# Fold the start-up block (constants, node rows, edge lists, sentinel rows) into the first projection pass

A Trainium2 kernel in raw Bass, reviewed for correctness before it was run.

## The reference

~~~python
import numpy as np
import jax
import jax.numpy as jnp
def _softmax(x, axis=-1):
    return jax.nn.softmax(x, axis=axis)
def _gelu(x):
    return jax.nn.gelu(x, approximate=True)
def _silu(x):
    return jax.nn.silu(x)
def _sigmoid(x):
    return jax.nn.sigmoid(x)
def _layernorm(x, axis=-1, eps=1e-05):
    m = jnp.mean(x, axis=axis, keepdims=True)
    v = jnp.var(x, axis=axis, keepdims=True)
    return (x - m) / jnp.sqrt(v + eps)
def _scatter_add(tgt, idx, src, axis=0):
    return tgt.at[idx].add(src)
def _segment_sum(src, seg, n):
    return jax.ops.segment_sum(src, seg, n)
kernel_name = 'mk_gnn_preln_d2_gnn_r16_1deaf7'
def setup_inputs(seed: int=0):
    np.random.seed(seed)
    _w = jnp.asarray
    def _rec_inputs():
        import jax
        import jax.numpy as jnp
        _gk = jax.random.key(seed)
        x = -0.0002117 + 1 * jax.random.normal(jax.random.fold_in(_gk, 1), (6250, 256), jnp.float32)
        src = jax.random.randint(jax.random.fold_in(_gk, 2), (100000,), 0, 6250, jnp.int32)
        dst = jax.random.randint(jax.random.fold_in(_gk, 3), (100000,), 0, 6250, jnp.int32)
        _o = jnp.argsort(dst, stable=True)
        src = src[_o]
        dst = dst[_o]
        return (x, src, dst)
    x, src, dst = _rec_inputs()
    def _L0_gnn_setup():
        import jax, jax.numpy as jnp
        import numpy as np
        N = 6250
        E = 50000
        EMB = 256
        HID = 256
        EPS = 1e-05
        def _pool_max(h, edge_src, edge_dst):
            pooled = jax.ops.segment_max(h[edge_src], edge_dst, num_segments=N)
            cnt = jax.ops.segment_sum(jnp.ones((edge_dst.shape[0],), h.dtype), edge_dst, num_segments=N)
            return jnp.where((cnt > 0)[:, None], pooled, jnp.zeros((), h.dtype))
        def _layernorm(x, g, b):
            mu = jnp.mean(x, axis=-1, keepdims=True)
            var = jnp.mean(jnp.square(x - mu), axis=-1, keepdims=True)
            return (x - mu) * jax.lax.rsqrt(var + EPS) * g + b
        key = jax.random.key(seed)
        ks = jax.random.split(key, 12)
        s = 0.05
        return {'embeddings': jax.random.normal(ks[0], (N, EMB), jnp.float32), 'edge_src': jax.random.randint(ks[1], (E,), 0, N, jnp.int32), 'edge_dst': jax.random.randint(ks[2], (E,), 0, N, jnp.int32), 'Wp1': jax.random.normal(ks[3], (HID, EMB), jnp.float32) * s, 'bp1': jnp.zeros((HID,), jnp.float32), 'Wm1': jax.random.normal(ks[4], (HID, EMB + HID), jnp.float32) * s, 'bm1': jnp.zeros((HID,), jnp.float32), 'Wm2': jax.random.normal(ks[5], (HID, 2 * HID), jnp.float32) * s, 'bm2': jnp.zeros((HID,), jnp.float32), 'Wm3': jax.random.normal(ks[6], (HID, 2 * HID), jnp.float32) * s, 'bm3': jnp.zeros((HID,), jnp.float32), 'ln2_g': jnp.ones((HID,), jnp.float32), 'ln2_b': jnp.zeros((HID,), jnp.float32), 'ln3_g': jnp.ones((HID,), jnp.float32), 'ln3_b': jnp.zeros((HID,), jnp.float32)}
    _L0_gnn_all = _L0_gnn_setup()
    _L0_gnn_in = {k: v for k, v in _L0_gnn_all.items() if k in ('Wp1', 'bp1', 'Wm1', 'bm1', 'Wm2', 'bm2', 'Wm3', 'bm3', 'ln2_g', 'ln2_b', 'ln3_g', 'ln3_b')}
    del _L0_gnn_all
    def _L1_gnn_setup():
        import jax, jax.numpy as jnp
        import numpy as np
        N = 1250
        E = 20000
        HID = 256
        HEADS = 8
        HD = HID // HEADS
        key = jax.random.key(seed)
        ks = jax.random.split(key, 12)
        scale = 1.0 / np.sqrt(HID).astype(np.float32)
        def lin_w(k):
            return jax.random.normal(k, (HID, HID), jnp.float32) * scale
        def lin_b(k):
            return jax.random.normal(k, (HID,), jnp.float32) * 0.01
        return {'h': jax.random.normal(ks[0], (N, HID), jnp.float32), 'Wq': lin_w(ks[1]), 'bq': lin_b(ks[2]), 'Wk': lin_w(ks[3]), 'bk': lin_b(ks[4]), 'Wv': lin_w(ks[5]), 'bv': lin_b(ks[6]), 'Wo': lin_w(ks[7]), 'bo': lin_b(ks[8]), 'rows': jax.random.randint(ks[9], (E,), 0, N), 'cols': jax.random.randint(ks[10], (E,), 0, N)}
    _L1_gnn_all = _L1_gnn_setup()
    _L1_gnn_in = {k: v for k, v in _L1_gnn_all.items() if k in ('Wq', 'bq', 'Wk', 'bk', 'Wv', 'bv', 'Wo', 'bo')}
    del _L1_gnn_all
    return {'x': x, 'src': src, 'dst': dst, 'L0_gnn_Wp1': _L0_gnn_in['Wp1'], 'L0_gnn_bp1': _L0_gnn_in['bp1'], 'L0_gnn_Wm1': _L0_gnn_in['Wm1'], 'L0_gnn_bm1': _L0_gnn_in['bm1'], 'L0_gnn_Wm2': _L0_gnn_in['Wm2'], 'L0_gnn_bm2': _L0_gnn_in['bm2'], 'L0_gnn_Wm3': _L0_gnn_in['Wm3'], 'L0_gnn_bm3': _L0_gnn_in['bm3'], 'L0_gnn_ln2_g': _L0_gnn_in['ln2_g'], 'L0_gnn_ln2_b': _L0_gnn_in['ln2_b'], 'L0_gnn_ln3_g': _L0_gnn_in['ln3_g'], 'L0_gnn_ln3_b': _L0_gnn_in['ln3_b'], 'L1_gnn_Wq': _L1_gnn_in['Wq'], 'L1_gnn_bq': _L1_gnn_in['bq'], 'L1_gnn_Wk': _L1_gnn_in['Wk'], 'L1_gnn_bk': _L1_gnn_in['bk'], 'L1_gnn_Wv': _L1_gnn_in['Wv'], 'L1_gnn_bv': _L1_gnn_in['bv'], 'L1_gnn_Wo': _L1_gnn_in['Wo'], 'L1_gnn_bo': _L1_gnn_in['bo']}
def reference(x, src, dst, L0_gnn_Wp1, L0_gnn_bp1, L0_gnn_Wm1, L0_gnn_bm1, L0_gnn_Wm2, L0_gnn_bm2, L0_gnn_Wm3, L0_gnn_bm3, L0_gnn_ln2_g, L0_gnn_ln2_b, L0_gnn_ln3_g, L0_gnn_ln3_b, L1_gnn_Wq, L1_gnn_bq, L1_gnn_Wk, L1_gnn_bk, L1_gnn_Wv, L1_gnn_bv, L1_gnn_Wo, L1_gnn_bo):
    import jax
    import jax.numpy as jnp
    def _L0_gnn_ref(embeddings, edge_src, edge_dst, Wp1, bp1, Wm1, bm1, Wm2, bm2, Wm3, bm3, ln2_g, ln2_b, ln3_g, ln3_b):
        import jax, jax.numpy as jnp
        import numpy as np
        N = 6250
        E = 50000
        EMB = 256
        HID = 256
        EPS = 1e-05
        def _pool_max(h, edge_src, edge_dst):
            pooled = jax.ops.segment_max(h[edge_src], edge_dst, num_segments=N)
            cnt = jax.ops.segment_sum(jnp.ones((edge_dst.shape[0],), h.dtype), edge_dst, num_segments=N)
            return jnp.where((cnt > 0)[:, None], pooled, jnp.zeros((), h.dtype))
        def _layernorm(x, g, b):
            mu = jnp.mean(x, axis=-1, keepdims=True)
            var = jnp.mean(jnp.square(x - mu), axis=-1, keepdims=True)
            return (x - mu) * jax.lax.rsqrt(var + EPS) * g + b
        h1 = jax.nn.relu(embeddings @ Wp1.T + bp1)
        p1 = _pool_max(h1, edge_src, edge_dst)
        x = jax.nn.relu(jnp.concatenate([embeddings, p1], axis=1) @ Wm1.T + bm1)
        p2 = _pool_max(x, edge_src, edge_dst)
        y2 = jax.nn.relu(jnp.concatenate([x, p2], axis=1) @ Wm2.T + bm2)
        x = _layernorm(y2 + x, ln2_g, ln2_b)
        p3 = _pool_max(x, edge_src, edge_dst)
        y3 = jax.nn.relu(jnp.concatenate([x, p3], axis=1) @ Wm3.T + bm3)
        x = _layernorm(y3 + x, ln3_g, ln3_b)
        return x
    def _L1_gnn_ref(h, Wq, bq, Wk, bk, Wv, bv, Wo, bo, rows, cols):
        import jax, jax.numpy as jnp
        import numpy as np
        N = 1250
        E = 20000
        HID = 256
        HEADS = 8
        HD = HID // HEADS
        n = h.shape[0]
        scaling = HD ** (-0.5)
        q = (h @ Wq + bq).reshape(n, HD, HEADS) * scaling
        k = (h @ Wk + bk).reshape(n, HD, HEADS)
        v = (h @ Wv + bv).reshape(n, HD, HEADS)
        s = jnp.einsum('edh,edh->eh', q[rows], k[cols])
        m = jax.ops.segment_max(s, rows, num_segments=n)
        e = jnp.exp(s - m[rows])
        z = jax.ops.segment_sum(e, rows, num_segments=n)
        attn = e / z[rows]
        out = jax.ops.segment_sum(attn[:, None, :] * v[cols], rows, num_segments=n)
        return out.reshape(n, -1) @ Wo + bo
    h = jnp.maximum(_layernorm(x, axis=-1), 0.0)
    x = x + _L0_gnn_ref(h, src, dst, L0_gnn_Wp1, L0_gnn_bp1, L0_gnn_Wm1, L0_gnn_bm1, L0_gnn_Wm2, L0_gnn_bm2, L0_gnn_Wm3, L0_gnn_bm3, L0_gnn_ln2_g, L0_gnn_ln2_b, L0_gnn_ln3_g, L0_gnn_ln3_b)
    h = jnp.maximum(_layernorm(x, axis=-1), 0.0)
    x = x + _L1_gnn_ref(h, L1_gnn_Wq, L1_gnn_bq, L1_gnn_Wk, L1_gnn_bk, L1_gnn_Wv, L1_gnn_bv, L1_gnn_Wo, L1_gnn_bo, src, dst)
    return x
_drawn_inputs = setup_inputs
def setup_inputs(seed=0):
    import zlib
    import numpy as np
    out = dict(_drawn_inputs(seed))
    spreads = {'L0_gnn_bp1': (0.0, 0.1),
     'L0_gnn_bm1': (0.0, 0.1),
     'L0_gnn_bm2': (0.0, 0.1),
     'L0_gnn_bm3': (0.0, 0.1),
     'L0_gnn_ln2_g': (1.0, 0.2),
     'L0_gnn_ln2_b': (0.0, 0.1),
     'L0_gnn_ln3_g': (1.0, 0.2),
     'L0_gnn_ln3_b': (0.0, 0.1)}
    factors = {'L1_gnn_bq': 64.0, 'L1_gnn_bk': 64.0, 'L1_gnn_bv': 8.0, 'L1_gnn_bo': 8.0}
    for name, (base, spread) in spreads.items():
        noise = np.random.default_rng([zlib.crc32(name.encode()), seed]).standard_normal(out[name].shape)
        drawn = base * np.exp(spread * noise) if base else spread * noise
        out[name] = jnp.asarray(drawn.astype(out[name].dtype))
    for name, factor in factors.items():
        out[name] = (out[name] * factor).astype(out[name].dtype)
    return out
~~~

## The kernel before

This version passed the check below.

Parts that the change does not touch are left out, as marked.

~~~python
from contextlib import ExitStack
import concourse.bass as bass
from concourse import mybir
F32, BF16, I32, I16 = mybir.dt.float32, mybir.dt.bfloat16, mybir.dt.int32, mybir.dt.int16
ALU, ACT, AX = mybir.AluOpType, mybir.ActivationFunctionType, mybir.AxisListType
P = 128
D = 256
KC = D // P
HEADS = 8
HD = D // HEADS
EPS = 1e-5
NEG = -1e30
FAR = 1_000_000.0
ACC = D + HEADS
KV = 2 * D
STATE = ACC + HEADS
SLOT = 4
R = 3
UN = 7
J = 9
C = 3
STEPS = J // C
T = 3
UB = 3
W = 1024
COLS = W.bit_length() - 1
LEVELS = COLS + P.bit_length() - 1
NODES = 8192
class Count:
    def __init__(self, sem, start=0):
        self.sem, self.base = sem, start
    def of(self, i, u, per=UN):
# ... lines 33 to 35 left out
class Chain:
    def __init__(self, eng, sem):
        self.eng, self.sem, self.base = eng, sem, 0
    def inc(self, ins):
# ... lines 40 to 42 left out
    def link(self, ins):
        self.eng.wait_ge(self.sem, self.inc(ins))
def staged(eng, steps, un, stages):
    stages = [(delay, stage, rest[0] if rest else steps) for delay, stage, *rest in stages]
    turns = -(-max(delay + count for delay, _, count in stages) // un)
# ... lines 48 to 61 left out
def gnn_kernel(nc, x, src, dst, wp1, bp1, wm1, bm1, wm2, bm2, wm3, bm3, g2, b2, g3, b3,
               wq, bq, wk, bk, wv, bv, wo, bo, out):
    N, E = x.shape[0], src.shape[0]
    NT = -(-N // P)
    NT = -(-NT // UN) * UN
    TAIL = N - (NT - 1) * P
    NB = -(-(-(-E // P)) // J)
    NB = -(-NB // UB) * UB
    CH = NB * J
    LASTE = E - (P - 1) * CH
    EMPTY = P * CH
    PAD = NT * P - 1
    RP = -(-(-(-(E + (SLOT - 1) * N) // SLOT)) // P)
    NBA = -(-(-(-RP // R)) // UB) * UB
    RP = NBA * R
    SL = RP * SLOT
    NOROW = P * RP
    assert 0 < TAIL < P and 0 < LASTE < CH and PAD >= N and UB == T and NBA % T == 0 and NT * P >= N + T
    tab = nc.dram_tensor("tab", [NT * P, D], F32, kind="Internal").ap()
    hist = nc.dram_tensor("hist", [EMPTY + 1, D], F32, kind="Internal").ap()
    kvtab = nc.dram_tensor("kvtab", [NT * P, KV], F32, kind="Internal").ap()
    qtab = nc.dram_tensor("qtab", [NT * P, D], F32, kind="Internal").ap()
    ahist = nc.dram_tensor("ahist", [NOROW + 1, STATE], F32, kind="Internal").ap()
    in_order = nc.dram_tensor("in_order", [P * W, 1], I32, kind="Internal").ap()
    before_row = nc.dram_tensor("before_row", [NT * P, 2], F32, kind="Internal").ap()
# ... lines 87 to 91 left out
    ahist_p = ahist[0:NOROW, :].rearrange("(p j) f -> p j f", p=P)
    def rows(v, n=P):
        return bass.AP(tensor=v.tensor, offset=v.offset, ap=[[0, n], [1, v.shape[0]]])
    with ExitStack() as top:
        def scope():
            return ExitStack()
        names = {}
        def sb(stack, name, shape, dt=F32):
            names[name] = names.get(name, 0) + 1
            return stack.enter_context(nc.sbuf_tensor(f"{name}_{names[name]}", shape, dt))
        def sem(name):
            return top.enter_context(nc.semaphore(name))
        X = sb(top, "X", [P, NT, D])
# ... lines 105 to 128 left out
        trio = top.enter_context(nc.psum_tensor("trio", [P, 3 * 512], F32))
        wide = top.enter_context(nc.psum_tensor("wide", [P, 3 * 512], F32))
        tail = top.enter_context(nc.psum_tensor("tail", [P, 2 * 512], F32))
# ... lines 132 to 154 left out
        chain = Chain(nc.vector, sem("chain"))
        def block():
            return nc.Block()
        def ring(stack, name, width=D):
            return sb(stack, name, [P, UN, width])
        def hold(eng, who, sem, value):
            eng.wait_ge(sem, value)
            eng.sem_inc(s_held[who], 1)
        TURNED = (0, 1, 0, 1, 0, 1, 0)
        PRODUCT = (0, 1, 2, 0, 1, 2, 1)
        def prior(u, ring):
            return next(v for v in range(u - 1, u - UN - 1, -1) if ring[v % UN] == ring[u])
        def ps_T(u):
            return bank[TURNED[u]][:, 0:D]
        def ps_small(u):
            return bank[2 + 2 * PRODUCT[u]][:, 0:D]
        def ps_wide(u):
            return bank[3 + 2 * PRODUCT[u]][:, :]
        ones = sb(top, "ones", [P, P])
        keys_of = {w: nc.dram_tensor(f"keys{w}", [P * w + 2], I32, kind="Internal").ap() for w in (CH, RP)}
        with scope() as st0:
            zrow = sb(st0, "zrow", [1, D + STATE])
            pad2 = sb(st0, "pad2", [1, 2], I32)
            with block() as blk:
                @blk.gpsimd
                def _(g):
                    g.memset(ident[:, :], 0.0).then_inc(s_const, 1)
                    g.memset(ones[:, :], 1.0).then_inc(s_const, 1)
                    g.memset(src_ix[:, :], PAD).then_inc(s_const, 1)
                    g.memset(row_node[:, :], PAD).then_inc(s_const, 1)
                    g.memset(dst_ix[:, :], PAD).then_inc(s_const, 1)
                    g.memset(pad2[:, :], PAD).then_inc(s_const, 1)
                    g.memset(X[:, NT - 1, :], 0.0).then_inc(s_const, 1)
                    g.memset(eps[:, :], EPS).then_inc(s_const, 1)
                    g.memset(zrow[:, :], 0.0).then_inc(s_const, 1)
                    g.wait_ge(s_const, 9)
                    g.memset(zrow[:, D + D:D + ACC], 1.0).then_inc(s_const, 1)
                    g.affine_select(out=ident[:, :], in_=ident[:, :], compare_op=ALU.not_equal, fill=1.0,
                                    base=0, pattern=[[-1, P]], channel_multiplier=1).then_inc(s_const, 1)
                @blk.sync
                def _(sp):
                    for c in counts:
                        sp.sem_inc(c.sem, UN)
                    sp.dma_start(X[:, 0:NT - 1, :], x[0:(NT - 1) * P, :].rearrange("(t p) f -> p t f", p=P)).then_inc(s_load, 16)
                    sp.wait_ge(s_const, 11)
                    full = (P - 1) * CH
                    for dest, v in ((src_ix, src), (dst_ix, dst)):
                        sp.dma_start(dest[0:P - 1, 0:CH], v[0:full].rearrange("(p j) -> p j", j=CH)).then_inc(s_load, 16)
                        sp.dma_start(dest[P - 1:P, 0:LASTE], v[full:E].rearrange("(p j) -> p j", p=1)).then_inc(s_load, 16)
                    sp.dma_start(X[0:TAIL, NT - 1, :], x[(NT - 1) * P:N, :]).then_inc(s_load, 16)
                    sp.dma_start(hist[EMPTY:EMPTY + 1, :], zrow[:, 0:D]).then_inc(s_load, 16)
                    sp.dma_start(ahist[NOROW:NOROW + 1, :], zrow[:, D:D + STATE]).then_inc(s_load, 16)
                    for w, keys in keys_of.items():
                        sp.dma_start(keys[0:1].rearrange("(a b) -> a b", a=1), pad2[:, 0:1]).then_inc(s_load, 16)
                        sp.dma_start(keys[P * w + 1:P * w + 2].rearrange("(a b) -> a b", a=1), pad2[:, 1:2]).then_inc(s_load, 16)
                    sp.wait_ge(s_load, 16 * 12)
            loads = 12
        class Marks:
            def __init__(self, st, order, CH, reset, fix, flag, space, chains):
                self.order, self.CH, self.reset, self.fix, self.flag, self.chains = order, CH, reset, fix, flag, chains
                parts, start = [], 0
                for size in (CH + 2, CH + 2, CH + 1, CH, CH):
                    parts.append(space[:, start:start + size])
                    start += size
                self.near, self.nearf, self.neq, self.jp, self.jpi = parts
                self.near, self.jpi = self.near.bitcast(I32), self.jpi.bitcast(I32)
                self.first_i = sb(st, "first_i", [P, 1], I32)
                self.firstf = sb(st, "firstf", [P, 1])
                self.end = sb(st, "end", [P, chains])
                self.const0 = const_base[0]
                const_base[0] += 2
            def pool(self, g):
                g.iota(self.jpi[:, :], [[1, self.chains], [self.chains, self.CH // self.chains]], base=0, channel_multiplier=0).then_inc(s_const, 1)
                g.iota(self.first_i[:, :], [[0, 1]], base=0, channel_multiplier=self.CH).then_inc(s_const, 1)
            def sync(self, sp):
                CH, keys = self.CH, keys_of[self.CH]
                sp.dma_start(keys[1:P * CH + 1].rearrange("(p j) -> p j", j=CH), self.order[:, 0:CH]).then_inc(s_misc2.sem, 16)
                sp.wait_ge(s_misc2.sem, s_misc2.base + 16)
                sp.dma_start(self.near[:, :], bass.AP(tensor=keys.tensor, offset=keys.offset, ap=[[CH, P], [1, CH + 2]])).then_inc(s_misc2.sem, 16)
            def vector(self, v):
                CH, jp, nearf, neq, end, flag = self.CH, self.jp, self.nearf, self.neq, self.end, self.flag
# ... lines 236 to 259 left out
        def norm_stages(v, a, of_y):
            def stats(i, u):
                at = chain.inc(v.bn_stats(stat[:, u, :], of_y(i, u)))
                yield
                hold(v, "vector", chain.sem, at)
                v.bn_aggr(mv[:, u, :], stat[:, u, :]).then_inc(c_stat.sem, 1)
            def recip(i, u):
                v.wait_ge(c_sd.sem, c_sd.of(i, u))
                tile = bass.ds(i * UN + u, 1)
                at = chain.inc(v.reciprocal(rstd[:, tile], sd[:, u:u + 1]))
                yield
                v.wait_ge(chain.sem, at)
                v.scalar_tensor_tensor(out=nmr[:, tile], in0=mv[:, u, 0:1], scalar=-1.0,
                                       in1=rstd[:, tile], op0=ALU.mult, op1=ALU.mult).then_inc(c_norm.sem, 1)
            def sqrt(i, u):
                a.wait_ge(c_stat.sem, c_stat.of(i, u))
                a.activation(sd[:, u:u + 1], mv[:, u, 1:2], ACT.Sqrt, bias=eps[:, 0:1]).then_inc(c_sd.sem, 1)
            return stats, recip, sqrt
        def project(weights, emit, stores, store_sp, per_out, now, later, begin=None, shuffle=None, scatter=None):
            loaded = s_misc2.base + 16 * len(now)
            with scope() as st, block() as blk:
                h, hT = ring(st, "h"), ring(st, "hT")
                @blk.vector
                def _(v):
                    stats, recip, _ = norm_stages(v, None, lambda i, u: X[:, i * UN + u, :])
                    def finish(i, u):
                        if isinstance(i, int) and i * UN + u == 0:
                            v.wait_ge(s_misc2.sem, loaded)
                            if begin:
                                begin(v)
                        v.wait_ge(c_mm.sem, c_mm.of(i, u))
                        if stores:
                            v.wait_ge(s_st[u].sem, s_st[u].base + i * 16 * stores)
                        if scatter:
                            v.wait_ge(s_put[u], i * 16)
                        yield from emit(v, i, u)
                    stages = [(0, stats), (2, recip), (7, finish)]
                    if shuffle:
                        def first(i, u):
                            v.wait_ge(s_misc2.sem, loaded)
                            shuffle(v)
                            v.sem_inc(s_dve.sem, 1)
                        stages.append((3, first, 1))
                    staged(v, NT, UN, stages)
                @blk.scalar
                def _(a):
                    _, _, sqrt = norm_stages(None, a, None)
                    def relu(i, u):
                        a.wait_ge(c_norm.sem, c_norm.of(i, u))
                        a.wait_ge(c_T.sem, c_T.of(i - 1, u))
                        a.activation(h[:, u, :], X[:, i * UN + u, :], ACT.Relu, bias=nmr[:, bass.ds(i * UN + u, 1)],
                                     scale=rstd[:, bass.ds(i * UN + u, 1)]).then_inc(c_h.sem, 1)
                    def evac(i, u):
                        a.wait_ge(c_T.sem, c_T.of(i, u))
                        a.wait_ge(c_mm.sem, c_mm.of(i - 1, u))
                        a.activation(hT[:, u, :], ps_T(u), ACT.Copy).then_inc(c_hT.sem, 1)
                    staged(a, NT, UN, [(1, sqrt), (3, relu), (5, evac)])
                @blk.tensor
                def _(pe):
                    def turn(i, u):
                        pe.wait_ge(c_h.sem, c_h.of(i, u))
                        pe.wait_ge(c_hT.sem, c_hT.of(i, prior(u, TURNED)))
                        for k in range(KC):
                            t = pe.transpose(ps_T(u)[:, k * P:(k + 1) * P], h[:, u, k * P:(k + 1) * P], ident[:, :])
                        t.then_inc(c_T.sem, 1)
                    def multiply(i, u):
                        pe.wait_ge(c_hT.sem, c_hT.of(i, u))
                        pe.wait_ge(c_out.sem, c_out.of(i, prior(u, PRODUCT)))
                        for w, place in weights:
                            for k in range(KC):
                                m = pe.matmul(place(u), hT[:, u, k * P:(k + 1) * P], w(k), start=(k == 0), stop=(k == KC - 1))
                        m.then_inc(c_mm.sem, 1)
                    pe.wait_ge(s_misc2.sem, loaded)
                    if shuffle:
                        pe.wait_ge(s_dve.sem, s_dve.base + 1)
                    staged(pe, NT, UN, [(4, turn), (6, multiply)])
                if scatter:
                    @blk.gpsimd
                    def _(g):
                        def by_rank(i, u):
                            g.wait_ge(c_out.sem, c_out.of(i, u))
                            scatter(g, i, u)
                        staged(g, NT, UN, [(7, by_rank)])
                        for u in range(UN):
                            g.wait_ge(s_put[u], (NT // UN) * 16)
                if stores:
                    @blk.sync
                    def _(sp):
                        for dest, source in now:
                            sp.dma_start(dest, source).then_inc(s_misc2.sem, 16)
                        for dest, source in later:
                            sp.dma_start(dest, source).then_inc(s_load, 16)
                            load_base[0] += 16
                        def store(i, u):
                            sp.wait_ge(c_out.sem, c_out.of(i, u))
                            store_sp(sp, i, u)
                        staged(sp, NT, UN, [(7, store)])
                        for u in range(UN):
                            sp.wait_ge(s_st[u].sem, s_st[u].base + (NT // UN) * 16 * stores)
            s_misc2.close(16 * len(now))
            if shuffle:
                s_dve.close(1)
            for c in (c_stat, c_sd, c_norm, c_h, c_T, c_hT, c_mm, c_out):
                c.close(NT)
            for c in s_st:
                c.close((NT // UN) * 16 * stores)
        def max_pass(G, side, tiles, marks=None):
            with block() as blk:
                @blk.gpsimd
# ... lines 369 to 379 left out
                def _(v):
                    chain.link(v.memset(G[UB - 1][:, J - C:J, :], 0.0))
                    def place(b, n):
                        if n < NB:
                            v.tensor_copy(ix[:, b, 0:J].rearrange("p (j c) -> p c j", c=C),
                                          src_ix[:, 0:CH].rearrange("p (c s) -> p c s", c=C)[:, :, n * STEPS:(n + 1) * STEPS]).then_inc(c_eix.sem, 1)
                    for m in range(2):
                        place(m, m)
# ... lines 388 to 443 left out
        class LayerInput:
            def __init__(self, st, w, bias, from_x, to_x=None):
                self.w, self.bias, self.from_x, self.to_x = w, bias, from_x, to_x
                self.h, self.hT = sb(st, "h", [P, UB, D]), sb(st, "hT", [P, D])
# ... lines 448 to 455 left out
            def scalar(self, a):
# ... lines 457 to 463 left out
                return [(0, relu, NT)] if self.from_x else [], (0, evac, NT)
            def sync(self, sp):
                def load(i, b):
                    sp.wait_ge(c_T.sem, c_T.of(i - 1, b, UB))
# ... lines 468 to 485 left out
            def close(self):
# ... lines 487 to 490 left out
                else:
                    for b in range(UB):
                        s_tile[b].close(len(range(b, NT, UB)) * 16)
        def is_first(i, b, k=0, first=1):
            return isinstance(i, int) and i * UB + b < first and k == 0
        def times(i, b, per, k=None):
            return i * (UB * per) + (b * per + (per if k is None else k))
        class Sort:
            def __init__(self, st):
                self.full = [sb(st, "full", [P, W]) for _ in range(2)]
                self.half = [sb(st, "half", [P, W // 2]) for _ in range(2)]
# ... lines 502 to 530 left out
            def start_pool(self, g):
                g.iota(self.number[:, :], [[0, 1]], base=0, channel_multiplier=1).then_inc(s_const, 1)
                g.memset(self.full[0][:, :].bitcast(I32), PAD).then_inc(s_const, 1)
            def entry(self, n, second):
                n += self.cut if second else 0
# ... lines 536 to 585 left out
            def column(self, v, slot, k, s, after, t, made):
# ... lines 587 to 589 left out
                if after is None:
                    v.tensor_tensor(self.full[0][:, :].rearrange("p (e h) -> p h e", h=2)[:, slot, :], self.half[t][:, :], self.other[t],
                                    (ALU.min, ALU.max)[slot]).then_inc(self.ready, 1)
                    return
                h, to = slot >> 1, slot & 1
# ... lines 595 to 606 left out
            def cross(self, v, k, j, q, made, swaps):
# ... lines 608 to 610 left out
                v.scalar_tensor_tensor(out=self.full[1 - q][:, :], in0=self.full[q][:, :], scalar=own, in1=self.swapped,
                                       op0=ALU.mult, op1=ALU.min).then_inc(self.ready, 1)
            def halves(self, v, slot, q, made):
                v.wait_ge(self.ready, made)
# ... lines 615 to 646 left out
        class Degrees:
            KEEP_AT = 4
            LOW = P // 2
            def __init__(self, st, sort):
                self.sort = sort
                self.HIGH = NT * P // self.LOW
# ... lines 653 to 666 left out
            def start_pool(self, g):
                self.sort.start_pool(g)
                g.iota(self.ti[:, 0:P], [[1, P]], base=0, channel_multiplier=0).then_inc(s_const, 1)
            def start(self, v):
                v.wait_ge(s_const, self.const0 + 1)
# ... lines 672 to 677 left out
            def vector(self, v):
# ... lines 679 to 689 left out
                return {0: [(0, perm)], 2: [(0, make(self.low, self.key_low, self.LOW))],
                        6: [(0, make(self.high, self.key_high, self.HIGH))]} | self.sort.fillers(v, False)
            def pool(self, g):
                return lambda i, b: None
            def sync(self, sp):
                pass
            def tensor(self, pe, turn_tile, multiply_tile):
# ... lines 697 to 708 left out
        class Sorting:
            KEEP_AT = 4
            def __init__(self, sort):
                self.sort = sort
            def start_pool(self, g):
# ... lines 714 to 716 left out
            def vector(self, v):
                return self.sort.fillers(v, True)
            def pool(self, g):
                return lambda i, b: None
            def sync(self, sp):
                pass
            def tensor(self, pe, turn_tile, multiply_tile):
# ... lines 724 to 728 left out
        class Spread:
            KEEP_AT = 7
            LOOK, FIND, TAKE, BEGIN = 1, 4, 7, 14
            def __init__(self, st, sort, fresh):
                self.sort, self.fresh = sort, fresh
                self.window, self.ti = (sb(st, n, [P, SL], I32) for n in ("window", "ti"))
# ... lines 735 to 744 left out
            def start_pool(self, g):
                g.iota(self.ti[:, :], [[1, SL]], base=0, channel_multiplier=0).then_inc(s_const, 1)
                g.iota(self.own_i[:, :], [[0, 1]], base=0, channel_multiplier=SL).then_inc(s_const, 1)
            def start(self, v):
                v.wait_ge(s_const, self.const0 + 2)
# ... lines 750 to 752 left out
                self.need = chain.inc(v.tensor_copy(self.iota, self.ti[:, :]))
            def sync(self, sp):
                sp.dma_start(in_order.rearrange("(p w) o -> p (w o)", p=P), self.sort.full[0][:, :].bitcast(I32)).then_inc(self.stored, 16)
            def pool(self, g):
                def stage(i, b):
                    n = i * UB + b
                    if n == self.LOOK:
                        g.wait_ge(self.sort.table, 16)
                        g.indirect_dma_start(self.first[:, :], None, before_row, bass.IndirectOffsetOnAxis(row_node[:, 0:1], 0)).then_inc(self.looked, 16)
                    if n == self.TAKE:
                        g.wait_ge(self.stored, 16)
# ... lines 764 to 766 left out
            def vector(self, v):
                def find(i, b):
                    if i * UB + b == self.FIND:
                        v.wait_ge(self.looked, 16)
                        v.wait_ge(chain.sem, self.need)
                        v.tensor_tensor(self.at[:, :], self.first[:, 0:1], self.own[:, :], ALU.add).then_inc(self.found, 1)
                        chain.link(v.tensor_tensor_scan(row_rank, ones[:, 0:1].to_broadcast([P, RP]), self.fresh, 0.0, ALU.mult, ALU.add))
                        chain.link(v.tensor_tensor(self.first[:, 1:2], self.first[:, 1:2], row_rank[:, 0:1], ALU.subtract))
# ... lines 775 to 860 left out
        class RowNodes:
            def __init__(self, space):
                parts, start = [], 0
                for size in (RP, RP, UN * P, UN * P, UN * RP, 2 * RP):
# ... lines 865 to 872 left out
                const_base[0] += 1
            def pool(self, g):
                g.iota(self.ti, [[1, RP]], base=0, channel_multiplier=0).then_inc(s_const, 1)
            def start(self, v):
                v.wait_ge(s_const, self.const0 + 1)
# ... lines 878 to 888 left out
            def tensor(self, pe):
# ... lines 890 to 895 left out
                return [(1, count)]
            def finish(self, v):
                v.wait_ge(self.mm.sem, self.mm.base + NT)
                chain.link(v.tensor_scalar(row_node[:, 0:RP], self.total, float(PAD), None, ALU.min))
        def find_rows(degrees, sort):
            HIGH, LOW = degrees.HIGH, degrees.LOW
# ... lines 902 to 1003 left out
        def carry_max(G):
            last = G[UB - 1][:, J - C:J, :]
            ALL = P * C
            with ExitStack() as st, block() as blk:
# ... lines 1008 to 1016 left out
                def _(pe):
# ... lines 1018 to 1020 left out
                    pe.wait_ge(s_dve.sem, s_dve.base + 1)
                    pe.matmul(bank[7][:, 0:ALL], ones[:, :], made, start=True, stop=True).then_inc(s_pe.sem, 1)
                    pe.wait_ge(s_dve.sem, s_dve.base + 2)
                    for c in range(C):
# ... lines 1025 to 1044 left out
                def _(g):
                    g.wait_ge(s_dve.sem, s_dve.base + 1)
                    for c in range(C):
                        g.indirect_dma_start(found[:, c, :], None, hist, bass.IndirectOffsetOnAxis(fix_ix[:, c:c + 1], 0),
                                             bounds_check=EMPTY - 1, oob_is_err=False).then_inc(s_misc.sem, 16)
                    g.wait_ge(s_dve.sem, s_dve.base + 3)
                    for c in range(C):
                        g.indirect_dma_start(hist, bass.IndirectOffsetOnAxis(fix_ix[:, c:c + 1], 0), found[:, c, :], None,
                                             bounds_check=EMPTY - 1, oob_is_err=False).then_inc(s_misc.sem, 16)
                    g.wait_ge(s_misc.sem, m0 + 32 * C)
            s_pe.close(2)
            s_dve.close(3)
            s_misc.close(32 * C)
        def node_gathers(blk, pool, table, width, last, nodes=None):
            @blk.gpsimd
            def _(g):
                if nodes:
                    nodes.pool(g)
                def gather(i, u):
                    g.wait_ge(c_ix.sem, c_ix.of(i, u))
                    g.wait_ge(c_T.sem, c_T.of(i - 1, u))
                    g.indirect_dma_start(pool[:, u, 0:width], None, table, bass.IndirectOffsetOnAxis(nix[:, u:u + 1], 0)).then_inc(s_gat[u].sem, 16)
                staged(g, NT, UN, [(0, gather)])
        def place_ix(v, rows_of):
# ... lines 1069 to 1072 left out
        def combine(G, U, w, gain, bias, to_table, beside=None):
            residual = gain is not None
            with scope() as st, block() as blk:
# ... lines 1076 to 1082 left out
                store_at = 11 if residual else 7
                def small(u):
                    return bank[2 + TURNED[u]][:, 0:D]
                @blk.vector
                def _(v):
                    stats, recip, _ = norm_stages(v, None, lambda i, u: y[:, u, :])
                    def join(i, u):
# ... lines 1090 to 1095 left out
                        else:
                            v.tensor_tensor(y[:, u, :], small(u), U[:, i * UN + u, :], ALU.add).then_inc(c_y.sem, 1)
                    def stats_y(i, u):
                        v.wait_ge(c_y.sem, c_y.of(i, u))
# ... lines 1100 to 1179 left out
        def attention_pass(st, state, empty):
# ... lines 1181 to 1190 left out
            WINDOWS = NBA // T
# ... lines 1192 to 1197 left out
            HALF = SLOT * R // 2
            first = trio[:, 0:HALF * D].rearrange("p (k f) -> p k f", f=D)
            GATHERS = R * SLOT
# ... lines 1201 to 1205 left out
            with block() as blk:
                @blk.gpsimd
                def _(g):
                    def gather(i, b):
# ... lines 1210 to 1219 left out
                        for k in range(R * SLOT):
                            at = (k % R * NBA + n) * SLOT + k // R
                            g.indirect_dma_start(kvs[b][:, k, :], None, kvtab, bass.IndirectOffsetOnAxis(dst_ix[:, at:at + 1], 0)).then_inc(s_eg[b].sem, 16)
                    staged(g, NBA, UB, [(0, gather)])
                @blk.vector
                def _(v):
# ... lines 1226 to 1250 left out
                    def multiply(i, b):
# ... lines 1252 to 1258 left out
                        v.wait_ge(s_eg[b].sem, s_eg[b].base + (i * (16 * GATHERS) + 16 * GATHERS))
                        v.tensor_tensor(keys, keys, query[:, None, :, :].to_broadcast([P, SLOT, R, D]), ALU.mult).then_inc(c_scored, 1)
                    def weigh(half):
                        def stage(i, b):
# ... lines 1263 to 1352 left out
        def carry_attention(state):
            last = state[UB - 1]
            G8 = P // HEADS
            ALL = P * R
            with ExitStack() as st, block() as blk:
# ... lines 1358 to 1373 left out
                def _(pe):
                    pe.wait_ge(s_dve.sem, s_dve.base + 1)
                    for r in range(R):
                        ins = (last[:, r, 0:P], last[:, r, P:2 * P], wide_z[:, 0, r, :, :].rearrange("p a b -> p (a b)"),
                               wide_z[:, 1, r, :, :].rearrange("p a b -> p (a b)"))
                        for k, a in enumerate(ins):
                            pe.transpose(chains_of(turned[k])[:, r, :], a, ident[:, :])
                    pe.matmul(bank[7][:, 0:ALL], ones[:, :], made[:, :], start=True, stop=True).then_inc(s_pe.sem, 1)
                    pe.wait_ge(s_dve.sem, s_dve.base + 3)
                    for r in range(R):
# ... lines 1384 to 1432 left out
                def _(g):
                    g.wait_ge(s_dve.sem, s_dve.base + 1)
                    for r in range(R):
                        g.indirect_dma_start(found[:, r, :], None, ahist, bass.IndirectOffsetOnAxis(row_fix_ix[:, r:r + 1], 0),
                                             bounds_check=NOROW - 1, oob_is_err=False).then_inc(s_misc.sem, 16)
                    g.wait_ge(s_dve.sem, s_dve.base + 5)
                    for r in range(R):
                        g.indirect_dma_start(ahist, bass.IndirectOffsetOnAxis(row_fix_ix[:, r:r + 1], 0), found[:, r, :], None,
                                             bounds_check=NOROW - 1, oob_is_err=False).then_inc(s_misc.sem, 16)
                    g.wait_ge(s_misc.sem, m0 + 32 * R)
            s_pe.close(2)
            s_dve.close(5)
            c_e.close(2)
            s_misc.close(32 * R)
        def finish(w, bias):
            with ExitStack() as st, block() as blk:
                rz = sb(st, "rz", [P, UN, HEADS])
# ... lines 1450 to 1492 left out
                def _(sp):
                    def store(i, u):
                        sp.wait_ge(c_out.sem, c_out.of(i, u))
                        sp.dma_start(out[bass.ds((i * UN + u) * P, P), :], o[:, u, :]).then_inc(s_st[u].sem, 16)
                    staged(sp, NT, UN, [(UN, store, NT - 1)])
                    sp.wait_ge(c_out.sem, c_out.of(NT // UN - 1, UN - 1))
                    sp.dma_start(out[(NT - 1) * P:N, :], o[0:TAIL, UN - 1, :]).then_inc(s_st[UN - 1].sem, 16)
                    for u in range(UN):
                        sp.wait_ge(s_st[u].sem, s_st[u].base + NT // UN * 16)
        load_base = [loads * 16]
        def all_loaded():
            with block() as blk:
                @blk.sync
                def _(sp):
                    sp.wait_ge(s_load, load_base[0])
        def chunks(w):
            return w.rearrange("(k p) n -> p k n", p=P)
        with scope() as l0:
            def mat(name):
                return sb(l0, name, [P, KC, D])
            def vec(name):
                return sb(l0, name, [P, D])
            U = sb(l0, "U", [P, NT, D])
            w_m1a, w_m1b, w_m2a, w_m2b, w_m3a, w_m3b = (mat(n) for n in ("w_m1a", "w_m1b", "w_m2a", "w_m2b", "w_m3a", "w_m3b"))
            v_m1, v_g2, v_b2, v_g3, v_b3, v_m2, v_m3 = (vec(n) for n in ("v_m1", "v_g2", "v_b2", "v_g3", "v_b3", "v_m2", "v_m3"))
            with scope() as t:
                w_p1, v_p1 = sb(t, "w_p1", [P, KC, D]), sb(t, "v_p1", [P, D])
                now = [(w_p1[:, :, :], chunks(wp1)), (v_p1[:, :], rows(bp1))]
                later = [(w_m1a[:, :, :], chunks(wm1[0:D, :])), (w_m1b[:, :, :], chunks(wm1[D:2 * D, :])),
                  (w_m2a[:, :, :], chunks(wm2[0:D, :])), (w_m2b[:, :, :], chunks(wm2[D:2 * D, :])),
                  (w_m3a[:, :, :], chunks(wm3[0:D, :])), (w_m3b[:, :, :], chunks(wm3[D:2 * D, :])),
                  (v_m1[:, :], rows(bm1)), (v_g2[:, :], rows(g2)), (v_b2[:, :], rows(b2)),
                  (v_g3[:, :], rows(g3)), (v_b3[:, :], rows(b3)), (v_m2[:, :], rows(bm2)), (v_m3[:, :], rows(bm3))]
                o = ring(t, "o")
                def emit1(v, i, u):
                    at = chain.inc(v.tensor_tensor(o[:, u, :], ps_small(u), v_p1[:, :], ALU.add))
                    yield
                    v.wait_ge(chain.sem, at)
                    v.tensor_scalar(o[:, u, :], o[:, u, :], 0.0, None, ALU.max).then_inc(c_out.sem, 1)
                def store1(sp, i, u):
                    sp.dma_start(tab_t[bass.ds(i * UN + u, 1), :, :].rearrange("a p f -> p (a f)"), o[:, u, :]).then_inc(s_st[u].sem, 16)
                project([(lambda k: w_p1[:, k, :], ps_small)], emit1, 1, store1, 1, now, later)
            all_loaded()
            with scope() as g:
                G = [sb(g, f"G{b}", [P, J, D]) for b in range(UB)]
                end_row, end_col = sb(g, "end_row", [P, NT]), sb(g, "end_col", [P, NT])
                sort = Sort(g)
                with scope() as c:
                    degrees = Degrees(c, sort)
                    marks = Marks(c, dst_ix, CH, reset, fix_ix, flag, degrees.hot[:, :].bitcast(F32), C)
                    max_pass(G, degrees, LayerInput(c, w_m1a, v_m1, True), marks)
                    find_rows(degrees, sort)
                carry_max(G)
                combine(G, U, w_m1b, None, None, True, RowNodes(G[0][:, :, :].rearrange("p k f -> p (k f)").bitcast(BF16)))
                with scope() as c:
                    max_pass(G, Sorting(sort), LayerInput(c, w_m2a, v_m2, False))
                carry_max(G)
# ... lines 1550 to 1557 left out
        with scope() as l1:
# ... lines 1559 to 1562 left out
            with scope() as t:
# ... lines 1564 to 1568 left out
                SC = float(HD) ** -0.5
# ... lines 1570 to 1582 left out
                def emit2(v, i, u):
                    at = chain.inc(v.tensor_tensor(okv[:, u, 0:2 * D], ps_wide(u), v_kv[:, :], ALU.add))
                    yield
                    v.wait_ge(chain.sem, at)
                    v.scalar_tensor_tensor(out=o[:, u, :], in0=ps_small(u), scalar=SC, in1=v_q[:, :], op0=ALU.mult, op1=ALU.add).then_inc(c_out.sem, 1)
                def store2(sp, i, u):
                    sp.dma_start(kvtab_t[bass.ds(i * UN + u, 1), :, :].rearrange("a p f -> p (a f)"), okv[:, u, :]).then_inc(s_st[u].sem, 16)
# ... lines 1590 to 1600 left out
_INS = [("x", "x"), ("src", "src"), ("dst", "dst"), ("wp1", "L0_gnn_Wp1"), ("bp1", "L0_gnn_bp1"), ("wm1", "L0_gnn_Wm1"),
# ... lines 1602 to 1605 left out
_TRANSPOSED = ("wp1", "wm1", "wm2", "wm3")
def kernel(**inputs):
# ... lines 1608 to 1612 left out
    for short, name in _INS:
# ... lines 1614 to 1616 left out
        args[short] = nc.dram_tensor(f"in_{short}", a.shape, mybir.dt.from_np(a.dtype), kind="ExternalInput").ap()
    n, d = inputs["x"].shape
    out = nc.dram_tensor("out_0", (n, d), F32, kind="ExternalOutput").ap()
# ... lines 1620 to 1623 left out
~~~

## The change

The separate opening block, which set the constants and loaded the node rows and edge lists before any compute began, is removed. A `Start` object now spreads that work over the engines of the first `project` call. Node rows arrive in seven chunks, each with its own semaphore, so normalisation can begin on the first chunk while the rest are in flight. The edge lists move to the gpsimd queue, cut so that 112 partitions go in one transfer. The sentinel rows and key pads are stored late, and `all_loaded` collects everything before the first max pass.

~~~diff
--- before.py
+++ after.py
@@ -171,45 +171,55 @@
         def ps_wide(u):
             return bank[3 + 2 * PRODUCT[u]][:, :]
         ones = sb(top, "ones", [P, P])
         keys_of = {w: nc.dram_tensor(f"keys{w}", [P * w + 2], I32, kind="Internal").ap() for w in (CH, RP)}
-        with scope() as st0:
-            zrow = sb(st0, "zrow", [1, D + STATE])
-            pad2 = sb(st0, "pad2", [1, 2], I32)
-            with block() as blk:
-                @blk.gpsimd
-                def _(g):
-                    g.memset(ident[:, :], 0.0).then_inc(s_const, 1)
-                    g.memset(ones[:, :], 1.0).then_inc(s_const, 1)
-                    g.memset(src_ix[:, :], PAD).then_inc(s_const, 1)
-                    g.memset(row_node[:, :], PAD).then_inc(s_const, 1)
-                    g.memset(dst_ix[:, :], PAD).then_inc(s_const, 1)
-                    g.memset(pad2[:, :], PAD).then_inc(s_const, 1)
-                    g.memset(X[:, NT - 1, :], 0.0).then_inc(s_const, 1)
-                    g.memset(eps[:, :], EPS).then_inc(s_const, 1)
-                    g.memset(zrow[:, :], 0.0).then_inc(s_const, 1)
-                    g.wait_ge(s_const, 9)
-                    g.memset(zrow[:, D + D:D + ACC], 1.0).then_inc(s_const, 1)
-                    g.affine_select(out=ident[:, :], in_=ident[:, :], compare_op=ALU.not_equal, fill=1.0,
-                                    base=0, pattern=[[-1, P]], channel_multiplier=1).then_inc(s_const, 1)
-                @blk.sync
-                def _(sp):
-                    for c in counts:
-                        sp.sem_inc(c.sem, UN)
-                    sp.dma_start(X[:, 0:NT - 1, :], x[0:(NT - 1) * P, :].rearrange("(t p) f -> p t f", p=P)).then_inc(s_load, 16)
-                    sp.wait_ge(s_const, 11)
-                    full = (P - 1) * CH
-                    for dest, v in ((src_ix, src), (dst_ix, dst)):
-                        sp.dma_start(dest[0:P - 1, 0:CH], v[0:full].rearrange("(p j) -> p j", j=CH)).then_inc(s_load, 16)
-                        sp.dma_start(dest[P - 1:P, 0:LASTE], v[full:E].rearrange("(p j) -> p j", p=1)).then_inc(s_load, 16)
-                    sp.dma_start(X[0:TAIL, NT - 1, :], x[(NT - 1) * P:N, :]).then_inc(s_load, 16)
-                    sp.dma_start(hist[EMPTY:EMPTY + 1, :], zrow[:, 0:D]).then_inc(s_load, 16)
-                    sp.dma_start(ahist[NOROW:NOROW + 1, :], zrow[:, D:D + STATE]).then_inc(s_load, 16)
-                    for w, keys in keys_of.items():
-                        sp.dma_start(keys[0:1].rearrange("(a b) -> a b", a=1), pad2[:, 0:1]).then_inc(s_load, 16)
-                        sp.dma_start(keys[P * w + 1:P * w + 2].rearrange("(a b) -> a b", a=1), pad2[:, 1:2]).then_inc(s_load, 16)
-                    sp.wait_ge(s_load, 16 * 12)
-            loads = 12
+        s_rows = [sem(f"s_rows{c}") for c in range(NT // UN)]
+        s_lists = sem("s_lists")
+        loads = 6
+        class Start:
+            def __init__(self, st):
+                self.zrow = sb(st, "zrow", [1, D + STATE])
+                self.pad2 = sb(st, "pad2", [1, 2], I32)
+            def pool(self, g):
+                zrow, pad2 = self.zrow, self.pad2
+                g.memset(X[:, NT - 1, :], 0.0).then_inc(s_const, 1)
+                g.memset(eps[:, :], EPS).then_inc(s_const, 1)
+                g.memset(ident[:, :], 0.0).then_inc(s_const, 1)
+                g.wait_ge(s_const, 3)
+                g.affine_select(out=ident[:, :], in_=ident[:, :], compare_op=ALU.not_equal, fill=1.0,
+                                base=0, pattern=[[-1, P]], channel_multiplier=1).then_inc(s_const, 1)
+                g.memset(src_ix[:, :], PAD).then_inc(s_const, 1)
+                g.memset(dst_ix[:, :], PAD).then_inc(s_const, 1)
+                g.memset(zrow[:, :], 0.0).then_inc(s_const, 1)
+                g.memset(pad2[:, :], PAD).then_inc(s_const, 1)
+                g.memset(row_node[:, :], PAD).then_inc(s_const, 1)
+                g.memset(ones[:, :], 1.0).then_inc(s_const, 1)
+                g.wait_ge(s_const, 10)
+                g.memset(zrow[:, D + D:D + ACC], 1.0).then_inc(s_const, 1)
+                whole = (P - 1) // 16 * 16
+                for dest, v in ((src_ix, src), (dst_ix, dst)):
+                    for first, last in ((0, whole), (whole, P - 1)):
+                        g.dma_start(dest[first:last, 0:CH], v[first * CH:last * CH].rearrange("(p j) -> p j", j=CH)).then_inc(s_lists, 16)
+                    g.dma_start(dest[P - 1:P, 0:LASTE], v[(P - 1) * CH:E].rearrange("(p j) -> p j", p=1)).then_inc(s_lists, 16)
+            def rows(self, sp, c):
+                tiles = min(UN, NT - 1 - c * UN)
+                sp.dma_start(X[:, c * UN:c * UN + tiles, :], x[c * UN * P:(c * UN + tiles) * P, :].rearrange("(t p) f -> p t f", p=P)).then_inc(s_rows[c], 16)
+            def sync(self, sp):
+                for c in range(1, NT // UN):
+                    self.rows(sp, c)
+                sp.wait_ge(s_const, 1)
+                sp.dma_start(X[0:TAIL, NT - 1, :], x[(NT - 1) * P:N, :]).then_inc(s_rows[NT // UN - 1], 16)
+            def small(self, sp):
+                sp.wait_ge(s_const, 11)
+                sp.dma_start(hist[EMPTY:EMPTY + 1, :], self.zrow[:, 0:D]).then_inc(s_load, 16)
+                sp.dma_start(ahist[NOROW:NOROW + 1, :], self.zrow[:, D:D + STATE]).then_inc(s_load, 16)
+                for w, keys in keys_of.items():
+                    sp.dma_start(keys[0:1].rearrange("(a b) -> a b", a=1), self.pad2[:, 0:1]).then_inc(s_load, 16)
+                    sp.dma_start(keys[P * w + 1:P * w + 2].rearrange("(a b) -> a b", a=1), self.pad2[:, 1:2]).then_inc(s_load, 16)
+            def await_rows(self, v, t):
+                if t % UN == 0:
+                    c = t // UN
+                    v.wait_ge(s_rows[c], 16 if c < NT // UN - 1 else 32)
         class Marks:
             def __init__(self, st, order, CH, reset, fix, flag, space, chains):
                 self.order, self.CH, self.reset, self.fix, self.flag, self.chains = order, CH, reset, fix, flag, chains
                 parts, start = [], 0
@@ -274,15 +284,18 @@
             def sqrt(i, u):
                 a.wait_ge(c_stat.sem, c_stat.of(i, u))
                 a.activation(sd[:, u:u + 1], mv[:, u, 1:2], ACT.Sqrt, bias=eps[:, 0:1]).then_inc(c_sd.sem, 1)
             return stats, recip, sqrt
-        def project(weights, emit, stores, store_sp, per_out, now, later, begin=None, shuffle=None, scatter=None):
+        def project(weights, emit, stores, store_sp, per_out, now, later, begin=None, shuffle=None, scatter=None, start=None):
             loaded = s_misc2.base + 16 * len(now)
             with scope() as st, block() as blk:
                 h, hT = ring(st, "h"), ring(st, "hT")
                 @blk.vector
                 def _(v):
                     stats, recip, _ = norm_stages(v, None, lambda i, u: X[:, i * UN + u, :])
+                    def arrived(i, u):
+                        start.await_rows(v, i * UN + u)
+                        yield from stats(i, u)
                     def finish(i, u):
                         if isinstance(i, int) and i * UN + u == 0:
                             v.wait_ge(s_misc2.sem, loaded)
                             if begin:
@@ -292,9 +305,9 @@
                             v.wait_ge(s_st[u].sem, s_st[u].base + i * 16 * stores)
                         if scatter:
                             v.wait_ge(s_put[u], i * 16)
                         yield from emit(v, i, u)
-                    stages = [(0, stats), (2, recip), (7, finish)]
+                    stages = [(0, arrived if start else stats), (2, recip), (7, finish)]
                     if shuffle:
                         def first(i, u):
                             v.wait_ge(s_misc2.sem, loaded)
                             shuffle(v)
@@ -303,8 +316,10 @@
                     staged(v, NT, UN, stages)
                 @blk.scalar
                 def _(a):
                     _, _, sqrt = norm_stages(None, a, None)
+                    if start:
+                        a.wait_ge(s_const, 2)
                     def relu(i, u):
                         a.wait_ge(c_norm.sem, c_norm.of(i, u))
                         a.wait_ge(c_T.sem, c_T.of(i - 1, u))
                         a.activation(h[:, u, :], X[:, i * UN + u, :], ACT.Relu, bias=nmr[:, bass.ds(i * UN + u, 1)],
@@ -329,11 +344,17 @@
                             for k in range(KC):
                                 m = pe.matmul(place(u), hT[:, u, k * P:(k + 1) * P], w(k), start=(k == 0), stop=(k == KC - 1))
                         m.then_inc(c_mm.sem, 1)
                     pe.wait_ge(s_misc2.sem, loaded)
+                    if start:
+                        pe.wait_ge(s_const, 4)
                     if shuffle:
                         pe.wait_ge(s_dve.sem, s_dve.base + 1)
                     staged(pe, NT, UN, [(4, turn), (6, multiply)])
+                if start:
+                    @blk.gpsimd
+                    def _(g):
+                        start.pool(g)
                 if scatter:
                     @blk.gpsimd
                     def _(g):
                         def by_rank(i, u):
@@ -344,13 +365,21 @@
                             g.wait_ge(s_put[u], (NT // UN) * 16)
                 if stores:
                     @blk.sync
                     def _(sp):
+                        if start:
+                            for c in counts:
+                                sp.sem_inc(c.sem, UN)
+                            start.rows(sp, 0)
                         for dest, source in now:
                             sp.dma_start(dest, source).then_inc(s_misc2.sem, 16)
+                        if start:
+                            start.sync(sp)
                         for dest, source in later:
                             sp.dma_start(dest, source).then_inc(s_load, 16)
                             load_base[0] += 16
+                        if start:
+                            start.small(sp)
                         def store(i, u):
                             sp.wait_ge(c_out.sem, c_out.of(i, u))
                             store_sp(sp, i, u)
                         staged(sp, NT, UN, [(7, store)])
@@ -1504,8 +1533,9 @@
             with block() as blk:
                 @blk.sync
                 def _(sp):
                     sp.wait_ge(s_load, load_base[0])
+                    sp.wait_ge(s_lists, 6 * 16)
         def chunks(w):
             return w.rearrange("(k p) n -> p k n", p=P)
         with scope() as l0:
             def mat(name):
@@ -1530,9 +1560,9 @@
                     v.wait_ge(chain.sem, at)
                     v.tensor_scalar(o[:, u, :], o[:, u, :], 0.0, None, ALU.max).then_inc(c_out.sem, 1)
                 def store1(sp, i, u):
                     sp.dma_start(tab_t[bass.ds(i * UN + u, 1), :, :].rearrange("a p f -> p (a f)"), o[:, u, :]).then_inc(s_st[u].sem, 16)
-                project([(lambda k: w_p1[:, k, :], ps_small)], emit1, 1, store1, 1, now, later)
+                project([(lambda k: w_p1[:, k, :], ps_small)], emit1, 1, store1, 1, now, later, start=Start(t))
             all_loaded()
             with scope() as g:
                 G = [sb(g, f"G{b}", [P, J, D]) for b in range(UB)]
                 end_row, end_col = sb(g, "end_row", [P, NT]), sb(g, "end_col", [P, NT])
~~~

## The check

The check is the build for the chip, then a run in the instruction-level simulator with its race detector on. The run must end, and the outputs must be finite and agree with the reference within bounds. The ways it can end:

A. it passes
B. a data race: two accesses to the same memory (SBUF, PSUM or DRAM) that nothing orders, a PSUM bank conflict among them
C. a semaphore race: a wait that different increments can meet, or an increment or clear that is not ordered with a wait and can change what the wait sees
D. deadlock or hang: instructions wait on each other for ever, whether the build finds the cycle, the simulator stops, or the run times out
E. NaN or inf turns up in an output or on the way
F. wrong values: finite, but they differ from the reference by more than the check allows
G. a read of memory that was never written or still holds another tile's data, or an access out of bounds
H. the build refuses the kernel: no space, an operand or instruction that the hardware rules do not allow, or a check of the builder such as low-precision accumulation
I. the chip stops the program with an error

## The review, before the run

Sizes: N=6250 and E=100000 give NT=49, TAIL=106, NB=87, CH=783, LASTE=559, and NT // UN = 7 row chunks.

**Least trusted place: the counters' starting credit.** `sp.sem_inc(c.sem, UN)` used to be separated from every use by the end of a block. It now runs in the same block as the engines that increment and wait on those counters.
- Vector's first act is `v.wait_ge(s_rows[c], 16 ...)` with c=0. The DMA that raises `s_rows[0]` is issued by `start.rows(sp, 0)`, after all the `sem_inc` calls in SP's order.
- So the first vector increment of `c_stat` follows the credit. Scalar waits for `c_stat` at 8, which is 7 from SP and 1 from vector.
- `c_sd`, `c_norm`, `c_h`, `c_T`, `c_hT`, `c_mm` and `c_out` are all incremented downstream of that.
- Waits that only need the credit, such as `c_T.of(i - 1, u)` at i=0, come after a wait already ordered behind SP. No other set of increments can meet them.

**X tiles.**
- Chunks 0 to 5 hold seven tiles each. Chunk 6 gets `min(7, 48 - 42)` = 6 tiles plus the tail DMA, two increments of 16, and `await_rows` asks for 32 there.
- Tile 48's memset is the first `s_const` increment. The tail DMA waits for 1, so the padding rows reach vector through the same 32.
- Scalar's `relu` reads X only after `c_norm` of that tile, which vector issues after the chunk wait.
- `t % UN == 0` needs a Python integer. `Chain` hands out wait values on the Python side and `Spread` compares step numbers directly, so `staged` is very probably unrolled. Its body is not shown.
- `arrived` remains a generator through `yield from`.

**`s_const`.**
- The order is X, eps, ident, affine_select, src_ix, dst_ix, zrow, pad2, row_node, ones, zrow's ones: 11 in all, as before, so later `const_base` values still fit.
- Scalar waits for 2 (eps) and PE for 4 (finished ident).
- The ident rewrite follows `wait_ge(s_const, 3)`, and the zrow rewrite follows 10.
- All increments come from one engine in order.

**Edge lists.**
- Partitions 0–111, 112–126 and 127 cover each list exactly: 127·783 + 559 = 100000.
- Both memsets finish before the wait for 10, so the DMAs do not race them.
- Six DMAs give 96, matching `sp.wait_ge(s_lists, 6 * 16)`. The first `project` call does not read the lists, and the end of the `all_loaded` block orders later readers.

**`s_load`.** Two sentinel rows and four pads make `loads = 6`. The later weights add 13, so the final wait is for 304. No intermediate wait exists on it here.

**Buffers freed in flight.** `zrow` and `pad2` belong to scope `t`, and SP does not wait for their DMAs inside `project`. Scope `t` closes before `all_loaded()`. No tensor is allocated until that block ends, so nothing overwrites them.

**Space.** zrow and pad2 add about 2.1 KiB per partition beside X, U, the weights and the rings. The visible tensors come to roughly 145 KiB, under the roughly 208 KiB that the Trainium skill's SBUF page calls usable. The max-pass peak is unchanged. Eight more semaphores should fit in the 256 on the core, of which some are reserved, though the existing count is partly hidden.

**Deadlock.** Pool waits only on its own increments. SP's waits for 1 and 11 depend only on Pool. All row DMAs are issued before SP waits for any `c_out`. There is no cycle.

**Second `project` call.** `start=None` leaves every new branch out. Numerics and PSUM use are untouched. No dtype changes, and the gpsimd copies are int32 to int32.

What remains is the detector's view of the merged credit, and the omitted helper bodies.

A 82%, B 5%, C 5%, D 2%, E 1%, F 1%, G 1%, H 3%, I 0%.

Forecast: A

## The result

The version passed the check. It also gave the right result on a Trainium2 chip.

## Which parts matter

Each of these was run through the same check:

- the change without its part at lines 348 to 353 (from `for dest, source in now:`) of the kernel before: deadlocked ("DeadlockException: Deadlock detected! / simulate(): machine quiescent with 9 timeline(s) still parked — deadlock: /   core 0 I-1097: parked on SemWait { wait: SyncWait { sync_type: semaphore, id: 107, ant_name: Some("c_h"), wait_mode: sem_ge_imm, wait_value: Some(8), wait_reg: None }, receive_overhead_ns: 12 }")

## Why

The change merges a block that used to finish first into the pass that uses its results. Each ordering the old block boundary gave to users inside that pass must now come from a semaphore; later users can rest on the end of a later block. The simulator's run with the race detector passed, and the chip gave the right result.

**The SP part is needed.** The one run with a part left out removed the additions around `for dest, source in now:`. That place holds the `sp.sem_inc(c.sem, UN)` credits, `start.rows(sp, 0)`, `start.sync(sp)` and `start.small(sp)`. The run deadlocked, and the one wait printed is on `c_h` for 8.
- The waiter is the tensor engine. In code order it comes after `pe.wait_ge(s_misc2.sem, loaded)` and `pe.wait_ge(s_const, 4)`, at `pe.wait_ge(c_h.sem, c_h.of(i, u))`. Eight is seven credits plus the first `relu`.
- `relu` waits for `c_norm`, which follows `recip`. `recip` waits for `c_sd` from `sqrt`, and `sqrt` waits for `c_stat`.
- `c_stat` comes from vector, whose first act is `v.wait_ge(s_rows[c], ...)` with c = 0. With the part gone, no DMA raises that semaphore.

The missing credit alone would also leave `sqrt` waiting for 8. The run does not separate the two causes, and eight other parked timelines are not printed.

**Credit before use.** SP issues all credits before `start.rows(sp, 0)`. Vector starts only when that DMA lands, so every counted increment follows the credit. With those two lines swapped, vector could increment `c_stat` before its credit with nothing ordering the two (not run).

**Rows before stores.** All row DMAs stand before `staged(sp, NT, UN, [(7, store)])`. Suppose `start.sync(sp)` stood after that call. SP would wait for `c_out` at the store of tile 1, if not already at that of tile 0. With the delays counted in steps, `finish` of tile 1 falls at step 8. At step 7, earlier in code order, vector would already wait for `s_rows[1]`, which SP had not yet issued. That would be a cycle (not run).

**Last row chunk.** Two DMAs add 16 each to `s_rows[6]`, and `await_rows` asks for 32 there. The tail DMA waits for `s_const` 1, the memset of the padding tile. A wait for 16 would let statistics read rows still in flight (not run).

**Constants.** Pool increments `s_const` in one order: X, eps, ident, then `affine_select` as the fourth. Scalar's wait for 2 therefore covers eps, and PE's wait for 4 covers the finished identity. The Trainium skill's GPSIMD page says consecutive Pool instructions are no barrier between cores. The waits for 3 and 10 precede the two rewrites, so they do not depend on program order.

**Edge lists.** The cuts at 112, 127 and 128 partitions cover 127·783 + 559 = 100000 entries. Six DMAs make 96, which `all_loaded` awaits.

**Sentinels.** Six plus thirteen increments of 16 give the 304 awaited on `s_load`.

The evidence does not test these smaller waits one by one, and the body of `staged` is left out above.

## On a chip

The result states that this version also gave the right output on a Trainium2 chip, so the simulator pass is not the only support. How often it was run there, and whether the overlap and the 112-partition cut save time, rests on nothing shown.

## The review in hindsight

The forecast was right. The step that decided it was noting that the DMA raising `s_rows[0]` "is issued by `start.rows(sp, 0)`, after all the `sem_inc` calls in SP's order", so vector cannot count before the credit.

The run without the SP part supports its arithmetic: the printed wait on `c_h` is for 8, the same seven-plus-one the review worked out for `c_stat`. The review found no cycle partly because "All row DMAs are issued before SP waits for any `c_out`", and the passing run bears out that there is none.

It stated openly that unrolling in `staged` was inferred, since that body is left out. No real flaw shows in it.

## What to carry to other kernels

When a start-up block is merged into the first pass that uses it, list every ordering its end supplied: starting credits, constants, loaded data, sentinel rows. Find the wait, or the end of a later block, that now supplies each one. Place credits ahead of the DMA whose arrival releases the first user, and before the issuing engine waits on a consumer, issue every load that the consumer needs in order to satisfy that wait. Where several DMAs in flight together share a semaphore, wait for their whole sum, since the Trainium skill's DMA page says an intermediate value does not tell which bytes have landed.
